# Graph network layer with edge aggregation, mean pooling and normalised three-layer MLP

A Trainium2 kernel in raw Bass, and a series of changes to it. Each change is traced through the code, then its result is given.

The kernel runs one program per engine inside a `Block`, and semaphores alone order the five programs. The sync queue loads rows, gpsimd gathers and scatters rows by index, the vector engine builds one-hot matrices and adds results, and the tensor engine multiplies rows by one-hots into PSUM banks. Edge sums collect in `VT` and `AT` through `pair`, `window` and `add_chunk`, with 77 chunks alternating between two window banks. `edge_part` then turns `VT` into a first-layer term, using two PSUM pairs in `E_ps` and the reciprocal counts that were broadcast into `Hs`. Finally `x` is reloaded as `X2`, the node sums are added, and three activated layers with batch statistics in `st` lead to the stored rows.

## The inputs

The reference program's inputs, by name, type and shape:

~~~text
x: float32 [12500, 64]
src: int32 [400000]
dst: int32 [400000]
edge_attr_64: float32 [400000, 64]
edge_weight: float32 [400000]
L0_gnn_W: float32 [64, 64]
L0_gnn_b: float32 [64]
L1_gnn_global_attr: float32 [512, 64]
L1_gnn_W1: float32 [192, 64]
L1_gnn_b1: float32 [64]
L1_gnn_W2: float32 [64, 64]
L1_gnn_b2: float32 [64]
L1_gnn_W3: float32 [64, 64]
L1_gnn_b3: float32 [64]
L1_gnn_g1: float32 [64]
L1_gnn_bt1: float32 [64]
L1_gnn_g2: float32 [64]
L1_gnn_bt2: float32 [64]
L1_gnn_g3: float32 [64]
L1_gnn_bt3: float32 [64]
~~~

## The kernel

This version passes the check below. Parts that the changes do not touch are left out, as marked.

~~~python
import concourse.bass as bass
from concourse import mybir
from contextlib import ExitStack
N = 12500
E = 400000
D = 64
P = 128
B = -(-N // P)
LAST = N - (B - 1) * P
NPAD = B * P
W = D + 1
T = 25
TT = E // P
CS = TT // T
ST = 5
KS = T // ST
KB = ST * B
UB = 5
HU = 7
HV = 16
HT = 15
HP = -(-(TT + T) // HT) * HT
HG = 42 * HT
HS = -(-HP // HG)
HR = HU * HT
HC = HV * HT
TG = 13
CA = 77
EG = CA * P * TG
TA = 18
NT = (E - EG) // P
NB = NT // TA
SPAN = 7
KEY = SPAN * B
KH = KEY // 2
RA = TA * SPAN
BI = 5
NI = CS // UB - 2
XB = 2
TB = BI * TA
RB = max(CA, NB)
UNIT = 1024
UT = UNIT // P
NU = -(-E // UNIT)
NL = 35
LR = 7
PPC = 7
NP = 2 * NL * PPC + LR
PR = 7
ON_ACT = (1, 3, 5, 8, 10, 12)
LEAD = 3
AHEAD = PPC - 5
CW = -(-TG // 3)
BY_ACT = [n % (2 * PPC) in ON_ACT for n in range(2 * PPC + LEAD)]
MADE = [BY_ACT[0:n + 1].count(BY_ACT[n]) for n in range(2 * PPC + LEAD)]
A_BANK = [(0, 1, 2, 5, 7)[n % 5] for n in range(30)] + [0, 1, 2, 5, 0, 1]
A_PREV = [max([m for m in range(n) if A_BANK[m] == A_BANK[n]], default=None) for n in range(2 * TA)]
LAST_7 = max(n for n in range(2 * TA) if A_BANK[n] == 7)
P_BANK = [(2, 3, 5, 6, 7)[j % 5] for j in range(2 * PPC)]
P_BACK = [min(d for d in range(1, 2 * PPC + 1) if P_BANK[(j - d) % (2 * PPC)] == P_BANK[j]) for j in range(2 * PPC)]
NG = 7
GB = B // NG
GC = GB * D
GP = GB // 2
COLS = B // 2 * P
BAD = P - LAST
H0 = 4 * P
H1 = GC - H0
OUTSIDE = 16384.0
EPS = 1e-5
assert HU * HV >= B and HT % ST == 0
assert CS * T == TT and TT * P == E and EG + NB * TA * P == E and RA <= P and NB == BI * NI + 1 + XB and TB <= P and TA % 3 == 0
assert UB * (NI + 2) == CS and UB == BI and NP - LR + 2 >= NU + B - 1 and 2 * NL + 6 < CA
assert 2 * PPC % LR == 0 and 2 * PPC % PR == 0 and not BY_ACT[0] and CA % 2 == 1
def gnn_kernel(nc, x, src, dst, ea, ew, w0, b0, gattr, w1, b1, w2, b2, w3, b3, g1, bt1, g2, bt2, g3, bt3, out):
    f32, bf16, f16, i32 = mybir.dt.float32, mybir.dt.bfloat16, mybir.dt.float16, mybir.dt.int32
    ALU, ACT, AX = mybir.AluOpType, mybir.ActivationFunctionType, mybir.AxisListType
# ... lines 78 to 85 left out
    h_tab = nc.dram_tensor("h_tab", [NPAD, D], f32).ap()
    sorted_d = nc.dram_tensor("sorted_d", [NU * UNIT, W], f32).ap()
    units_v = sorted_d.rearrange("(r j) d -> r (j d)", j=UT)
    base_d = nc.dram_tensor("base_d", [RB, 2], f32).ap()
    basei_d = nc.dram_tensor("basei_d", [RB, 2], i32).ap()
    cnt_d = nc.dram_tensor("cnt_d", [1, NPAD], f32).ap()
    rec_d = nc.dram_tensor("rec_d", [1, NPAD], f32).ap()
    ctx = ExitStack()
    with ctx:
        def sb(name, shape, dt=f32):
            return ctx.enter_context(nc.sbuf_tensor(name, shape, dt))
        def sem(name):
            return ctx.enter_context(nc.semaphore(name))
        VT = sb("VT", [P, (B + 1) * P])
        AT = sb("AT", [P, (B + 1) * P])
        Hs = sb("Hs", [P, B * D])
        S1 = sb("S1", [P, HP // 2 + 1 + UB * T * W])
        A = VT[:, 0:B * RA]
# ... lines 104 to 106 left out
        DB = (HU + HV) * HG // 2
        dst_all = AT[0:CA, DB:DB + P * TG].bitcast(i32)
        dst_rest = AT[0:NB, DB + P * TG:DB + P * TG + P * TA].bitcast(i32)
        EB = HP // 2 + 1
# ... lines 111 to 115 left out
        LB = 2 * TG * D + TG * P
        ld = S1[:, LB:LB + LR * UT * W].rearrange("p (q t w) -> p q t w", q=LR, t=UT)
        PB = LB + LR * UT * W
# ... lines 119 to 135 left out
        def pair_bufs(a):
            v = a.rearrange("p (k q n) -> p k q n", k=4, q=2)
            return v[:, 0], v[:, 1], v[:, 2], v[:, 3]
# ... lines 139 to 151 left out
        O = sb("O", [P, KS, KB], f16)
# ... lines 153 to 241 left out
        ln_r = sb("ln_r", [P, 2, GB])
        ln_q = sb("ln_q", [P, GB])
        eps_t = sb("eps_t", [P, 1])
        st = sb("st", [P, 16])
        bias = sb("bias", [P, 3])
        sums = sb("sums", [P, 16])
        PS = ctx.enter_context(nc.psum_tensor("PS", [P, 8 * 512], f32))
        def bank(n, width, parts_n=P):
            return PS[0:parts_n, n * 512:n * 512 + width]
        A_ps = [bank(n, KH) for n in A_BANK]
        rank_ps = [bank(4, KB), bank(7, KB)]
        MT_ps = [PS[n * D:(n + 1) * D, 5 * 512:5 * 512 + RA] for n in range(2)]
        MT_all = bank(5, RA)
        small_ps = PS[:, 3 * 512 + 448:3 * 512 + 464]
        M_ps = PS[0:RA, 3 * 512 + 128:3 * 512 + 192]
        aT_ps = bank(6, 5 * TB).rearrange("p (n t) -> p n t", t=TB)
        ab_ps = PS[0:RA, 6 * 512 + 5 * TB:6 * 512 + 5 * TB + BI]
        aw_ps = bank(3, P, D)
        iota_ps = bank(4, P)
        cnt_ps = bank(5, HC, HR)
        cntT_ps = bank(6, HU, HV * ST)
        ex_ps = bank(7, HV * ST, HU)
        tot_ps = PS[0:HU, 7 * 512 + 100:7 * 512 + 101]
        rb_ps = PS[0:HU, 7 * 512 + 102:7 * 512 + 103]
        row_ps = bank(4, (B + 1) * ST, 2)
        st_ps = PS[0:B, 6 * 512 + 20:6 * 512 + 22]
        cum_ps = PS[0:B, 6 * 512 + 16:6 * 512 + 17]
        beta_ps = bank(5, NP)
        dup_ps = bank(7, NP)
        win_ps = [bank(n, P) for n in (0, 1)]
        pair_ps = [bank(n, P, W) for n in P_BANK]
        f_ps = bank(7, P, D)
        T_ps = [PS[:, j * P:(j + 1) * P] for j in range(GP)]
        T_all = PS[:, 0:GC]
        V_ps = [PS[:, 1024 + j * P:1024 + (j + 1) * P] for j in range(GP)]
        V_all = PS[:, 1024:1024 + GC]
        Z_ps = [[bank(4, H0), bank(5, H1)], [bank(6, H0), bank(7, H1)]]
        E_ps = [[bank(5, H0), bank(6, H1)], [bank(2, H0), bank(3, H1)]]
        Y_ps = [PS[:, 0:GC], PS[:, 1024:1024 + GC]]
        s_in = sem("x_loaded")
        s_src = sem("src_loaded")
        s_w = sem("weights_loaded")
        s_da = sem("dst_loaded")
        s_zero = sem("zeros_ready")
        s_iota = sem("iotas_ready")
        s_const = sem("constants_ready")
        s_hi = sem("buckets_ready")
        s_hb = sem("buckets_narrowed")
        s_vb = sem("low_buckets_narrowed")
        s_hot = sem("digit_one_hots_ready")
        s_hp = sem("digit_one_hots_counted")
        s_cs2 = sem("streams_summed")
        s_ct = sem("digit_counts_product")
# ... lines 295 to 364 left out
        s_ep = sem("edge_part_product")
        s_em = sem("edge_part_ready")
        s_na = sem("node_sums_added")
        s_a1 = sem("first_layer_activated")
        s_fok = sem("extra_buffers_free")
        s_fl = sem("extra_edges_loaded")
# ... lines 371 to 389 left out
        s_y = sem("normed_ready")
        s_yT = sem("normed_transposed")
        s_o = sem("out_rows_ready")
        s_out = [sem("out_stored_even"), sem("out_stored_odd")]
        cuts = [2 + (2 * UB - 2) * i // NG for i in range(NG + 1)]
        block = ctx.enter_context(nc.Block())
        @block.sync
        def _(sp):
            def load_rows(c, q):
                sp.dma_start(src_c[:, q, :], src_v[:, ds(c * T, T)]).then_inc(s_es[q], 16)
                sp.dma_start(es[:, q, :, 0:D],
                             ea_v[:, ds(c * T * D, T * D)].rearrange("p (t d) -> p t d", d=D)).then_inc(s_es[q], 16)
            def load_x(to):
                sp.dma_start(to[:, 0:(B - 1) * D].rearrange("p (b d) -> p b d", d=D),
                             x[0:(B - 1) * P, :].rearrange("(b p) d -> p b d", p=P)).then_inc(s_in, 16)
                sp.dma_start(to[0:LAST, (B - 1) * D:B * D], x[(B - 1) * P:N, :]).then_inc(s_in, 16)
            def load_batches(g, b, nb):
                sp.wait_ge(s_ak, g)
                for n in range(3):
                    a = tile_v[n][ds(b * TA, nb * TA), :]
                    sp.dma_start(arow_i[0:nb * TA, n, :], a.bitcast(i32) if n == 2 else a).then_inc(s_al, 16)
            def load_chunk(c, q):
                for to, a in zip((gsrc_i, gdst_i, gew), chunk_of):
                    sp.dma_start(to[:, q, 0:TG], a[ds(c * P, P), :]).then_inc(s_gm[q], 16)
            def refill(c, q, rounds):
                sp.wait_ge(s_sc[q], 16 * T * rounds)
                load_rows(c, q)
            sp.dma_start(src_i, src_v).then_inc(s_src, 16)
            sp.wait_ge(s_zero, 1)
            sp.dma_start(units_v[E // UT:NU * P, :], zrow).then_inc(s_da, 16)
            load_x(X1)
            for n, w in enumerate((w0, w1[0:D, :], w1[D:2 * D, :], w2, w3)):
                for o in (0, D):
                    sp.dma_start(Wd[o:o + D, n, o:o + D], w).then_inc(s_w, 16)
            sp.dma_start(Wo[:, D:P], w1[D:2 * D, :]).then_inc(s_w, 16)
            with nc.allow_non_contiguous_dma(reason="columns of 64 values"):
                for n, v in enumerate((b1, b2, b3, g1, g2, g3, bt1, bt2, bt3)):
                    for o in (0, D):
                        sp.dma_start(vecs[o:o + D, n:n + 1], v.rearrange("(d o) -> d o", o=1)).then_inc(s_w, 16)
                sp.dma_start(gcol[:, :], gattr[0:1, :].rearrange("o d -> d o")).then_inc(s_w, 16)
            for o in (0, D):
                sp.dma_start(w1c[:, o:o + D], w1[2 * D:3 * D, :]).then_inc(s_w, 16)
            sp.dma_start(brow[:, :], b0.rearrange("(o d) -> o d", o=1).broadcast_to([P, D])).then_inc(s_w, 16)
            load_chunk(0, 0)
            load_chunk(1, 1)
            for n in range(3):
                a = tile_v[n][0:TA, :]
                sp.dma_start(arow_i[0:TA, n, :], a.bitcast(i32) if n == 2 else a).then_inc(s_al, 16)
            sp.wait_ge(s_vb, 1)
            sp.wait_ge(s_const, 1)
# ... lines 440 to 444 left out
            for i in range(NG):
                if 0 < i <= UB:
                    refill(UB + i - 1, i - 1, 1)
                sp.wait_ge(s_Hs, i + 2)
                sp.dma_start(hv[:, i * GB:(i + 1) * GB, :],
                             Hs[:, i * GC:(i + 1) * GC].rearrange("p (b d) -> p b d", d=D)).then_inc(s_Ho[i % 2], 16)
                if i == 1:
                    sp.wait_ge(s_bs, 1)
# ... lines 453 to 469 left out
            def load_unit(p, q):
                r = sp.value_load(tau_i[0:1, ds(p, 1)], min_val=0, max_val=(NU - 1) * P)
                sp.dma_start(ld[:, q, :, :].rearrange("p t w -> p (t w)"), units_v[ds(r, P), :]).then_inc(s_ld[q], 16)
            def next_unit(p, q):
                sp.wait_ge(s_pp, p - LR + 1)
                load_unit(p, q)
            def next_chunk(c, q):
                sp.wait_ge(s_wp, c + 1)
                load_chunk(c, q)
            for p in range(LR):
                load_unit(p, p)
            with sp.Fori(0, NL) as i:
                for j in range(2 * PPC):
                    if j % PPC == AHEAD + 1:
                        next_chunk(2 * i + 2 + j // PPC, j // PPC)
                    next_unit(2 * PPC * i + LR + j, j % LR)
            for c in range(2 * NL + 2, CA):
                next_chunk(c, c % 2)
                if c == 2 * NL + 2:
                    sp.wait_ge(s_vt, 1)
                    sp.dma_start(cnt_d, VT[D:W, 0:NPAD]).then_inc(s_cs, 16)
                    sp.wait_ge(s_cs, 16)
                    sp.dma_start(cnt_s[:, :], cnt_d.rearrange("o (p f) -> (o p) f", p=P)).then_inc(s_cl, 16)
                    sp.wait_ge(s_rc, 1)
                    sp.dma_start(rec_d.rearrange("o (p f) -> (o p) f", p=P), cnt_s[:, :]).then_inc(s_rs, 16)
                    sp.wait_ge(s_rs, 16)
                    with nc.allow_non_contiguous_dma(reason="one row for 64 partitions"):
                        for q in range(2):
                            sp.dma_start(Hs[q * D:(q + 1) * D, :].rearrange("p (j n) -> p j n", n=P),
                                         rec_d.rearrange("o (j q n) -> o q j n", q=2, n=P)[:, q].broadcast_to([D, B // 2, P])).then_inc(s_rl, 16)
            sp.wait_ge(s_zero, 2)
            load_x(X2)
            sp.wait_ge(s_wa, CA + 2)
            extra = sp.value_load(nf_i[0:1, 0:1], min_val=0, max_val=CS)
            with sp.If(extra > 0), sp.Fori(0, extra) as i:
                sp.wait_ge(s_fok, i + 1)
                for to, a in zip((gsrc_i, gdst_i, gew), all_v):
                    sp.dma_start(to[:, 0, :], a[ds(i * P, P), :]).then_inc(s_fl, 16)
            o_v = out[0:(B - 1) * P, :].rearrange("(b p) d -> p b d", p=P)
            for i in range(NG):
                sp.wait_ge(s_o, i + 1)
                rows = o_rows[:, i, :].rearrange("p (b d) -> p b d", d=D)
                nb = GB if i < NG - 1 else GB - 1
                sp.dma_start(o_v[:, i * GB:i * GB + nb, :], rows[:, 0:nb, :]).then_inc(s_out[i % 2], 16)
            sp.dma_start(out[(B - 1) * P:N, :], o_rows[0:LAST, NG - 1, GC - D:GC]).then_inc(s_out[(NG - 1) % 2], 16)
            sp.wait_ge(s_out[0], 16 * 5)
            sp.wait_ge(s_out[1], 16 * 3)
        @block.gpsimd
        def _(pool):
# ... lines 519 to 529 left out
            g.iota(slot_i, pattern=[[0, TA], [1, SPAN]], base=0, channel_multiplier=0).then_inc(s_iota, 1)
            def scatter(c, q, by_step=False):
                if not by_step:
                    pool.wait_ge(s_pos, c + 1)
# ... lines 534 to 541 left out
            def gather(c, q, rounds):
                pool.wait_ge(s_gm[q], 48 * rounds)
                pool.wait_ge(s_wp, c + 1)
                pool.sem_inc(s_pace, 1)
                for t in range(TG):
                    pool.indirect_dma_start(
                        out=gat[:, q, t * D:(t + 1) * D], out_offset=None, in_=h_tab,
                        in_offset=bass.IndirectOffsetOnAxis(ap=gsrc_i[:, q, t:t + 1], axis=0)).then_inc(s_g[q], 16)
# ... lines 550 to 562 left out
            gather(CA - 1, 0, CA // 2 + 1)
            pool.wait_ge(s_wa, CA + 2)
            extra = pool.value_load(nf_i[0:1, 0:1], min_val=0, max_val=CS)
            with pool.If(extra > 0), pool.Fori(0, extra) as i:
# ... lines 567 to 573 left out
        def _(act):
            def column(c, q, rounds):
                act.wait_ge(s_es[q], 32 * rounds)
                nc.scalar.activation(es[:, q, :, D], src_c[:, q, :], ACT.Identity, bias=ones[:, 0:1]).then_inc(s_col, 1)
            def square(n, xc, sq):
                act.wait_ge(s_xc, n + 1)
                nc.scalar.activation(sq, xc, ACT.Square).then_inc(s_sq, 1)
            def deviation(n, q):
                act.wait_ge(s_var, n + 1)
                nc.scalar.activation(ln_r[:, q, :], ln_v[:, q, :], ACT.Sqrt, bias=eps_t[:, :], scale=1.0 / D).then_inc(s_std, 1)
            def transposed_h(n, hT):
                act.wait_ge(s_hTp, n + 1)
                nc.scalar.copy(hT, T_all).then_inc(s_hTs, 1)
            def next_starts(m):
                act.wait_ge(s_R, m + 1)
                nc.scalar.copy(starts_r[:, :], rank_ps[KS % 2]).then_inc(s_nx, 1)
# ... lines 590 to 610 left out
            def tile_weights(b, k):
                for h in range(2):
                    act.wait_ge(s_ap, 2 * (TA * b + k) + h + 5)
                    nc.scalar.copy(A_out[:, h * (B // 2):(h + 1) * (B // 2), k * SPAN:(k + 1) * SPAN],
                                   A_ps[2 * k + h].rearrange("p (h d) -> p h d", d=SPAN)).then_inc(s_ke, 1)
            def batch_rows(b):
                act.wait_ge(s_Hd, b + 1)
                nc.scalar.copy(MT_sb[:, :], MT_all).then_inc(s_MT, 1)
            def batch_columns(b):
                act.wait_ge(s_Mp, b + 1)
                nc.scalar.copy(M_sb[0:RA, :], M_ps).then_inc(s_Ms, 1)
            def tiles(b, before):
                batch_rows(before)
                for k in range(TA):
                    tile_weights(b, k)
                    if k == 2:
                        batch_columns(before)
# ... lines 628 to 638 left out
            def pair(p, j, rounds):
                q = j % LR
                act.wait_ge(s_ld[q], 16 * rounds)
                nc.scalar.activation(nprel[:, MADE[j] % 2, :], ld[:, q, :, D], ACT.Identity, bias=bases2[:, ds(p, 1)], scale=-1.0)
                nc.scalar.drain()
                act.wait_ge(s_pa, p)
                for t in range(UT):
                    nc.scalar.activation(poh[j % PR][:, t * P:(t + 1) * P], iota_f[:, :], ACT.Abs,
                                         bias=nprel[:, MADE[j] % 2, t:t + 1])
                nc.scalar.drain()
                nc.scalar.activation(poh[j % PR], poh[j % PR], ACT.Relu, bias=ones[:, 0:1],
                                     scale=-1.0).then_inc(s_oha, 1)
            act.wait_ge(s_pt, 1)
            for j in range(LEAD):
                if BY_ACT[j]:
                    pair(j, j, 1)
            with act.Fori(0, NL) as i:
                for j in range(2 * PPC):
                    if BY_ACT[j + LEAD]:
                        pair(2 * PPC * i + j + LEAD, j + LEAD, 2 * PPC // LR * i + (j + LEAD) // LR + 1)
            act.wait_ge(s_b1, 1)
            def activate(to, z, n, col):
                return nc.scalar.activation(to, z, ACT.Relu, bias=bias[:, n:n + 1], accum_out=sums[:, col:col + 1])
            def activate_last(to, z, n, col):
                nc.scalar.activation(to[:, 0:H1 - BAD], z[:, 0:H1 - BAD], ACT.Relu, bias=bias[:, n:n + 1],
                                     accum_out=sums[:, col:col + 1])
                return nc.scalar.activation(to[0:D, H1 - BAD:H1], z[0:D, H1 - BAD:H1], ACT.Relu, bias=bias[0:D, n:n + 1],
                                            accum_out=sums[0:D, 15:16])
            def first_layer(i):
                for h in range(2):
                    act.wait_ge(s_z, 2 * i + h + 1)
                    (activate if 2 * i + h + 1 < 2 * NG else activate_last)(
                        Rl[:, i * GC + h * H0:i * GC + H0 + h * H1], Z_ps[0][h], 0, 2 * i + h).then_inc(s_a1, 1)
            square(NG, xc2[:, 0, :], sq2[:, 0, :])
            for i in range(NG):
                if i + 1 < NG:
                    q = (i + 1) % 2
                    square(NG + i + 1, xc2[:, q, :], sq2[:, q, :])
                deviation(NG + i, i % 2)
                if i:
                    first_layer(i - 1)
                transposed_h(NG + i, hT2[:, 0, :])
            first_layer(NG - 1)
            for n in range(3):
                if n:
                    act.wait_ge(s_wr, n)
                    for i in range(NG):
                        for h in range(2):
                            act.wait_ge(s_z, 2 * NG * n + 2 * i + h + 1)
                            (activate if 2 * i + h + 1 < 2 * NG else activate_last)(
                                Rl[:, i * GC + h * H0:i * GC + H0 + h * H1], Z_ps[i % 2][h], n, 2 * i + h).then_inc(s_r, 1)
                act.wait_ge(s_mean, n + 1)
                nc.scalar.activation(sq_s[:, 0:COLS - BAD], Rl[:, 0:COLS - BAD], ACT.Square, bias=st[:, 2:3],
                                     accum_out=st[:, 3:4])
                nc.scalar.activation(sq_s[0:D, COLS - BAD:COLS], Rl[0:D, COLS - BAD:COLS], ACT.Square,
                                     bias=st[0:D, 2:3], accum_out=st[0:D, 4:5]).then_inc(s_dev, 1)
                act.wait_ge(s_vs, n + 1)
                nc.scalar.activation(st[:, 7:8], st[:, 6:7], ACT.Sqrt, bias=eps_t[:, :], scale=1.0 / N).then_inc(s_sd, 1)
            act.wait_ge(s_bn, 3)
            for i in range(NG):
                if i >= 2:
                    act.wait_ge(s_yT, i - 1)
                nc.scalar.activation(hg2[:, i % 2, :], Rl[:, i * GC:(i + 1) * GC], ACT.Identity, bias=st[:, 11:12],
                                     scale=st[:, 9:10]).then_inc(s_y, 1)
        @block.vector
        def _(dve):
            V = nc.vector
            def fence():
                V.drain()
            def by_block(a):
                return a.rearrange("p (b d) -> p b d", d=D)
            V.memset(X1[:, (B - 1) * D:B * D], 0.0)
            V.memset(zrow, 0.0)
            V.memset(Wd[:, :, :], 0.0)
# ... lines 713 to 780 left out
            def one_hots(m):
                for k in range(KS):
                    V.tensor_tensor(O[:, k, :].rearrange("p (b s) -> p b s", s=ST),
                                    iota_r[:, :].rearrange("p (b s) -> p b s", s=ST),
                                    hi_b[:, ds(m * T + k * ST, ST)].unsqueeze(1).broadcast_to([P, B, ST]),
                                    ALU.is_equal).then_inc(s_O, 1)
            def ranks(m, q, n, freed=None, by_step=False, evicted=None):
                dve.wait_ge(s_L, m + 1)
                if evicted is not None:
# ... lines 790 to 884 left out
            def mean_and_centre(xg, xc):
                V.tensor_reduce(ln_s[:, :], by_block(xg), AX.X, ALU.add)
                fence()
                V.tensor_scalar(ln_m[:, :], ln_s[:, :], 1.0 / D, None, ALU.mult)
                fence()
                V.tensor_tensor(by_block(xc), by_block(xg), ln_m[:, :].unsqueeze(2).broadcast_to([P, GB, D]),
                                ALU.subtract).then_inc(s_xc, 1)
            def normalise(n, q, xc, sq, hg):
                dve.wait_ge(s_sq, n + 1)
                V.tensor_reduce(ln_v[:, q, :], by_block(sq), AX.X, ALU.add).then_inc(s_var, 1)
                scale(n, q, xc, hg)
            def scale(n, q, xc, hg):
                dve.wait_ge(s_std, n + 1)
                V.reciprocal(ln_q[:, :], ln_r[:, q, :])
                fence()
                V.scalar_tensor_tensor(out=by_block(hg), in0=by_block(xc), scalar=0.0,
                                       in1=ln_q[:, :].unsqueeze(2).broadcast_to([P, GB, D]),
                                       op0=ALU.max, op1=ALU.mult).then_inc(s_h, 1)
            def table_rows(i):
                dve.wait_ge(s_Hp, i + 1)
                V.tensor_tensor(by_block(Hs[:, i * GC:(i + 1) * GC]), by_block(V_all),
                                brow[:, :].unsqueeze(1).broadcast_to([P, GB, D]), ALU.add).then_inc(s_Hs, 1)
            dve.wait_ge(s_in, 32)
            dve.wait_ge(s_w, 16 * 33)
            mean_and_centre(X1[:, 0:GC], xc1[:, 0, :])
# ... lines 910 to 992 left out
            def columns(g, b, nb):
                dve.wait_ge(s_at, g + 1)
                V.tensor_copy(acol[:, :].rearrange("p (n t) -> p n t", t=TB)[:, :, 0:nb * TA], aT_ps[:, 0:2, 0:nb * TA])
                V.tensor_scalar(rown[0:RA, 0:nb], ab_ps[:, 0:nb], slot_of[0:RA, :], None, ALU.add)
                fence()
                V.tensor_tensor(rown[0:RA, 0:nb], rown[0:RA, 0:nb],
                                bases[0:RA, :].rearrange("p (c f) -> p f c", f=2)[:, 1, ds(b, nb)], ALU.subtract)
                fence()
            def add_batch(b):
                to = dve.value_load(bases_i[0:1, ds(2 * b + 1, 1)], min_val=0, max_val=N - 1)
                dve.wait_ge(s_aw, b + 1)
                a = AT[0:D, ds(to, P)]
                V.tensor_tensor(a, a, aw_ps, ALU.add)
# ... lines 1006 to 1040 left out
            def chunk_places(c, q, rounds):
                dve.wait_ge(s_gm[q], 48 * rounds)
                V.tensor_copy(drel[:, 0:TG], gdst_i[:, q, 0:TG])
                fence()
                V.tensor_scalar(drel[:, 0:TG], drel[:, 0:TG], bases[:, ds(2 * c, 1)], outs[:, :], ALU.subtract, ALU.add)
                fence()
                dve.wait_ge(s_wp, c + 2)
            def chunk_weights(q, t0, t1):
                for t in range(t0, t1):
                    last = V.tensor_scalar(S_oh[:, t * P:(t + 1) * P], iota_f[:, :], drel[:, t:t + 1], gew[:, q, t:t + 1],
                                           ALU.is_equal, ALU.mult)
                return last
            def chunk(c, q, rounds):
                chunk_places(c, q, rounds)
                chunk_weights(q, 0, TG).then_inc(s_S, 1)
            def chunk_place(c):
                return dve.value_load(bases_i[0:1, ds(2 * c, 1)], min_val=0, max_val=N - 1)
            def add_chunk(c, q, to):
                dve.wait_ge(s_wp, c + 3)
                a = AT[0:D, ds(to, P)]
                V.tensor_tensor(a, a, win_ps[q][0:D, :], ALU.add)
                fence()
                V.tensor_tensor(a, a, win_ps[q][D:P, :], ALU.add).then_inc(s_wa, 1)
            def pair(p, j, rounds):
                q = j % LR
                dve.wait_ge(s_ld[q], 16 * rounds)
                V.tensor_scalar(prel[:, MADE[j] % 2, :], ld[:, q, :, D], bases2[:, ds(p, 1)], None, ALU.subtract)
                fence()
                V.tensor_tensor(poh[j % PR].rearrange("p (t i) -> p t i", i=P),
                                iota_ps.unsqueeze(1).broadcast_to([P, UT, P]),
                                prel[:, MADE[j] % 2, :].unsqueeze(2).broadcast_to([P, UT, P]), ALU.is_equal).then_inc(s_oh, 1)
            def pair_place(p):
                return dve.value_load(beta_i[0:1, ds(p, 1)], min_val=0, max_val=NPAD)
            def add_pair(p, j, to):
                dve.wait_ge(s_pp, p + 1)
                a = VT[0:W, ds(to, P)]
                V.tensor_tensor(a, a, pair_ps[j % (2 * PPC)], ALU.add).then_inc(s_pa, 1)
# ... lines 1078 to 1083 left out
            with dve.Fori(0, NL) as i:
                p0 = 2 * PPC * i
                to = pair_place(p0)
                for j in range(2 * PPC):
# ... lines 1088 to 1092 left out
                    if j + 1 < 2 * PPC:
                        to = pair_place(p0 + j + 1)
                    if BY_ACT[j + LEAD]:
                        fence()
# ... lines 1097 to 1112 left out
            V.drain().then_inc(s_vt, 1)
            def edge_part(i):
                for h in range(2):
                    dve.wait_ge(s_ep, 2 * i + h + 1)
                    V.tensor_tensor(VT[:, 2 * i * GC + h * H0:2 * i * GC + H0 + h * H1], E_ps[i % 2][h],
                                    Hs[:, i * GC + h * H0:i * GC + H0 + h * H1], ALU.mult).then_inc(s_em, 1)
            for c in range(2 * NL + 1, CA):
                add_chunk(c - 1, (c - 1) % 2, chunk_place(c - 1))
                chunk(c, c % 2, c // 2 + 1)
                if c == 2 * NL + 1:
                    dve.wait_ge(s_cl, 16)
                    V.tensor_tensor(cnt_s[:, :], cnt_s[:, :], node_f[:, :], ALU.max)
                    fence()
                    V.reciprocal(cnt_s[:, :], cnt_s[:, :])
                    fence()
                    V.tensor_tensor(cnt_s[:, :], cnt_s[:, :], node_f[:, :], ALU.mult).then_inc(s_rc, 1)
                if c == 2 * NL + 3:
                    dve.wait_ge(s_rl, 32)
                    for i in range(2):
                        edge_part(i)
                if c == 2 * NL + 4:
                    for i in range(2, NG):
                        edge_part(i)
                    fence()
                    V.memset(X2[:, (B - 1) * D:B * D], 0.0)
                    V.drain().then_inc(s_zero, 1)
            add_chunk(CA - 1, 0, chunk_place(CA - 1))
            fence()
            extra = dve.value_load(nf_i[0:1, 0:1], min_val=0, max_val=CS)
            with dve.If(extra > 0), dve.Fori(0, extra) as i:
                dve.wait_ge(s_fl, 48 * i + 48)
                dve.wait_ge(s_fd, 16 * T * i + 16 * T)
                rows = xgat.rearrange("p (t d) -> p t d", d=D)
                V.tensor_tensor(rows, rows, gew[:, 0, :].unsqueeze(2).broadcast_to([P, T, D]), ALU.mult)
                V.tensor_copy(drel[:, :], gdst_i[:, 0, :])
                fence()
                with dve.Fori(0, B) as j:
                    dve.wait_ge(s_fm, i * B + j + 1)
                    V.tensor_tensor(Sx.rearrange("p (t i) -> p t i", i=P), iota_f[:, :].unsqueeze(1).broadcast_to([P, T, P]),
                                    drel[:, :].unsqueeze(2).broadcast_to([P, T, P]), ALU.is_equal).then_inc(s_fs, 1)
                    dve.wait_ge(s_fm, i * B + j + 2)
                    V.tensor_scalar(drel[:, :], drel[:, :], float(P), None, ALU.subtract)
                    a = AT[0:D, ds(j * P, P)]
                    V.tensor_tensor(a, a, f_ps, ALU.add)
                    fence()
                V.drain().then_inc(s_fok, 1)
            V.drain().then_inc(s_rest, 1)
            dve.wait_ge(s_in, 64)
            def centre(i):
                xg = X2[:, i * GC:(i + 1) * GC]
                dve.wait_ge(s_at2, i + 1)
                V.tensor_tensor(xg, xg, V_all, ALU.add).then_inc(s_na, 1)
                fence()
                mean_and_centre(xg, xc2[:, i % 2, :])
            centre(0)
            for i in range(NG):
                q = i % 2
                if i + 1 < NG:
                    centre(i + 1)
                dve.wait_ge(s_sq, NG + i + 1)
                V.tensor_reduce(ln_v[:, q, :], by_block(sq2[:, q, :]), AX.X, ALU.add).then_inc(s_var, 1)
                if i >= 2:
                    dve.wait_ge(s_hTp, NG + i - 1)
                scale(NG + i, q, xc2[:, q, :], hg2[:, q, :])
            for n in range(3):
                if n:
                    dve.wait_ge(s_r, 2 * NG * n)
                else:
                    dve.wait_ge(s_a1, 2 * NG)
                V.tensor_reduce(st[:, 0:1], sums[:, :], AX.X, ALU.add).then_inc(s_sum, 1)
                dve.wait_ge(s_tot, n + 1)
# ... lines 1184 to 1197 left out
                if n < 2:
                    V.tensor_scalar(Ws[:, :], Wd[:, 3 + n, :], st[:, 9:10], None, ALU.mult)
                    dve.wait_ge(s_bp, n + 1)
                    V.tensor_tensor(bias[:, n + 1:n + 2], small_ps[:, 4:5], vecs[:, n + 1:n + 2], ALU.add).then_inc(s_wr, 1)
            for i in range(NG):
                dve.wait_ge(s_yT, i + 1)
                V.tensor_tensor(o_rows[:, i, :], X2[:, i * GC:(i + 1) * GC], Y_ps[i % 2], ALU.add).then_inc(s_o, 1)
        @block.tensor
        def _(pe):
            mm = nc.tensor.matmul
            def transpose_h(hg):
                for j in range(GP):
                    last = nc.tensor.transpose(T_ps[j], hg[:, j * P:(j + 1) * P], ident[:, :])
                return last
            def table_product(i):
# ... lines 1213 to 1218 left out
                last.then_inc(s_Hp, 1)
            def starts_product(m, first=False):
                pe.wait_ge(s_O, KS * m + KS)
                if first:
# ... lines 1223 to 1239 left out
            pe.wait_ge(s_cs2, 1)
            mm(cntT_ps, csum[:, :], sel_u[:, :], start=True, stop=True).then_inc(s_ct, 1)
            pe.wait_ge(s_ctT, 1)
            mm(ex_ps, cntT[:, :], before[0:HV * ST, 0:HV * ST], start=True, stop=True)
            mm(tot_ps, cntT[:, :], ones[0:HV * ST, 0:1], start=True, stop=True).then_inc(s_ex, 1)
            pe.wait_ge(s_tu, 1)
            mm(rb_ps, before[0:HU, 0:HU], tot_u[:, 0:1], start=True, stop=True).then_inc(s_rb, 1)
            pe.wait_ge(s_ou, 1)
            for u in range(HU):
# ... lines 1249 to 1261 left out
            mm(st_ps[:, 0:1], orow[:, :].rearrange("p (b s) -> p b s", s=ST)[:, 0:B, 0], ones[0:1, 0:1], start=True, stop=True)
            mm(st_ps[:, 1:2], nrow[:, :], ones[0:1, 0:1], start=True, stop=True).then_inc(s_st, 1)
            pe.wait_ge(s_cn, 1)
            mm(cum_ps, before[0:B, 0:B], stf[:, 3:4], start=True, stop=True).then_inc(s_cu, 1)
            pe.wait_ge(s_cc, 1)
            mm(beta_ps, ones[0:B, :], c1, start=True, stop=True)
            mm(dup_ps, ones[0:B, :], c2, start=True, stop=True).then_inc(s_bp2, 1)
            pe.wait_ge(s_nw, 1)
            mm(small_ps[:, 6:7], ones[:, :], badf[:, 3:4], start=True, stop=True)
            mm(small_ps[:, 1:2], w1c[:, :], gcol[:, :], start=True, stop=True).then_inc(s_cum, 1)
            def transposed(g, nb):
                nt = nb * TA
                pe.wait_ge(s_ak, g + 1)
                mm(ab_ps[:, 0:nb], tile_of[0:nt, :], abatch[0:nt, 0:nb], start=True, stop=True)
                for n in range(5):
                    last = nc.tensor.transpose(aT_ps[:, n, 0:nt], arow[0:nt, n, :], ident[0:nt, 0:nt])
                last.then_inc(s_at, 1)
            def batch_columns(b):
                pe.wait_ge(s_MT, b + 1)
                mm(M_ps, MT_sb[:, :], fold[:, 0:D], start=True, stop=True).then_inc(s_Mp, 1)
            def batch_sum(b):
                pe.wait_ge(s_ro, b + 1)
                pe.wait_ge(s_Ms, b + 1)
                mm(aw_ps, M_sb[0:RA, :], roh[0:RA, :], start=True, stop=True).then_inc(s_aw, 1)
            def tiles(b, ranked, before=None, chunk=None):
                for k in range(TA):
# ... lines 1288 to 1306 left out
            def batch_rows(b, h0, h1):
                if h0 == 0:
                    pe.wait_ge(s_ke, 2 * TA * b + 2 * TA + 3)
                for h in range(h0, h1):
                    last = mm(MT_ps[h % 2], Hs[:, h * D:(h + 1) * D], A[:, h * RA:(h + 1) * RA], start=(h < 2), stop=(h >= B - 2))
                if h1 == B:
                    last.then_inc(s_Hd, 1)
# ... lines 1314 to 1331 left out
            def window(c, q, rounds):
                pe.wait_ge(s_S, c + 1)
                pe.wait_ge(s_g[q], 16 * TG * rounds)
                pe.wait_ge(s_wa, c + 1)
                for t in range(TG):
                    half = slice(t % 2 * D, t % 2 * D + D)
                    last = mm(win_ps[q][half, :], gat[:, q, t * D:(t + 1) * D], S_oh[:, t * P:(t + 1) * P],
                              start=(t < 2), stop=(t >= TG - 2))
                last.then_inc(s_wp, 1)
            def pair(p, j, made):
                pe.wait_ge(s_oha if BY_ACT[j] else s_oh, made)
                pe.wait_ge(s_pa, p + 6 - P_BACK[j % (2 * PPC)])
                for t in range(UT):
                    last = mm(pair_ps[j % (2 * PPC)], ld[:, j % LR, t, :], poh[j % PR][:, t * P:(t + 1) * P],
                              start=(t == 0), stop=(t == UT - 1))
                last.then_inc(s_pp, 1)
            pair(0, 0, 1)
            with pe.Fori(0, NL) as i:
                for j in range(2 * PPC):
                    pair(2 * PPC * i + j + 1, j + 1, BY_ACT[0:2 * PPC].count(BY_ACT[j + 1]) * i + MADE[j + 1])
                    if j % PPC == AHEAD - 1:
                        window(2 * i + j // PPC, j // PPC, i + 1)
            pair(2 * PPC * NL + 1, 1, BY_ACT[0:2 * PPC].count(BY_ACT[1]) * NL + MADE[1])
            def edge_part(i):
                ve = VT[0:D, i * GB * P:(i + 1) * GB * P].rearrange("p (j q n) -> p j q n", q=2, n=P)
                for h, (j0, j1) in enumerate(((0, H0 // P), (H0 // P, GP))):
                    if i >= 2:
                        pe.wait_ge(s_em, 2 * i + h - 3)
                    z = E_ps[i % 2][h].rearrange("p (j n) -> p j n", n=P)
                    mm(z, Wd[0:D, 2, :], ve[:, j0:j1, 0, :], start=True, stop=False)
                    mm(z, Wo[:, :], ve[:, j0:j1, 1, :], start=False, stop=True).then_inc(s_ep, 1)
            for c in range(2 * NL, CA):
                window(c, c % 2, c // 2 + 1)
                if c == 2 * NL + 2:
                    pe.wait_ge(s_vt, 1)
                    for i in range(2):
                        edge_part(i)
                if c == 2 * NL + 3:
                    for i in range(2, NG):
                        edge_part(i)
            extra = pe.value_load(nf_i[0:1, 0:1], min_val=0, max_val=CS)
            with pe.If(extra > 0), pe.Fori(0, extra) as i:
                with pe.Fori(0, B) as j:
                    pe.wait_ge(s_fs, i * B + j + 1)
                    for t in range(T):
                        last = mm(f_ps, xgat[:, t * D:(t + 1) * D], Sx[:, t * P:(t + 1) * P], start=(t == 0), stop=(t == T - 1))
                    last.then_inc(s_fm, 1)
            pe.wait_ge(s_rest, 1)
            def node_sums(i):
                for b in range(GB):
                    last = nc.tensor.transpose(V_all[:, b * D:(b + 1) * D], AT[0:D, (i * GB + b) * P:(i * GB + b + 1) * P],
                                               ident[0:D, 0:D])
                last.then_inc(s_at2, 1)
            def first_layer(i):
                pe.wait_ge(s_h, NG + i + 1)
                transpose_h(hg2[:, i % 2, :]).then_inc(s_hTp, 1)
                pe.wait_ge(s_hTs, NG + i + 1)
                for h in range(2):
                    if i:
                        pe.wait_ge(s_a1, 2 * i + h - 1)
                    mm(Z_ps[0][h], Wd[:, 1, :], hT2[:, 0, h * H0:H0 + h * H1], start=True, stop=False)
                    mm(Z_ps[0][h], ident[:, :], VT[:, 2 * i * GC + h * H0:2 * i * GC + H0 + h * H1],
                       start=False, stop=True).then_inc(s_z, 1)
            node_sums(0)
            pe.wait_ge(s_na, 1)
            node_sums(1)
            for i in range(NG):
                if i + 2 < NG:
                    pe.wait_ge(s_na, i + 2)
                    node_sums(i + 2)
                first_layer(i)
            for n in range(3):
                if n:
                    pe.wait_ge(s_wr, n)
                    for i in range(NG):
                        for h in range(2):
                            if i >= 2:
                                pe.wait_ge(s_r, 2 * NG * (n - 1) + 2 * i + h - 3)
                            mm(Z_ps[i % 2][h], Ws[:, :], Rl[:, i * GC + h * H0:i * GC + H0 + h * H1], start=True, stop=True).then_inc(s_z, 1)
                pe.wait_ge(s_sum, n + 1)
                mm(small_ps[:, 2:3], fold[:, :], st[:, 0:1], start=True, stop=True).then_inc(s_tot, 1)
                pe.wait_ge(s_vp, n + 1)
                mm(small_ps[:, 3:4], fold[:, :], st[:, 5:6], start=True, stop=True).then_inc(s_vtot, 1)
                if n < 2:
                    pe.wait_ge(s_bn, n + 1)
                    mm(small_ps[:, 4:5], Wd[:, 3 + n, :], st[:, 11:12], start=True, stop=True).then_inc(s_bp, 1)
            for i in range(NG):
                pe.wait_ge(s_y, i + 1)
                if i >= 2:
                    pe.wait_ge(s_o, i - 1)
                for j in range(GP):
                    last = nc.tensor.transpose(Y_ps[i % 2][:, j * P:(j + 1) * P], hg2[:, i % 2, j * P:(j + 1) * P], ident[:, :])
                last.then_inc(s_yT, 1)
_INS = ["x", "src", "dst", "edge_attr_64", "edge_weight", "L0_gnn_W", "L0_gnn_b", "L1_gnn_global_attr",
        "L1_gnn_W1", "L1_gnn_b1", "L1_gnn_W2", "L1_gnn_b2", "L1_gnn_W3", "L1_gnn_b3",
        "L1_gnn_g1", "L1_gnn_bt1", "L1_gnn_g2", "L1_gnn_bt2", "L1_gnn_g3", "L1_gnn_bt3"]
def kernel(**inputs):
# ... lines 1429 to 1433 left out
    for name in _INS:
        a = np.ascontiguousarray(inputs[name])
        arrays[f"in_{name}"] = a
        args.append(nc.dram_tensor(f"in_{name}", a.shape, mybir.dt.from_np(a.dtype), kind="ExternalInput").ap())
    out = nc.dram_tensor("out_0", (N, D), mybir.dt.float32, kind="ExternalOutput").ap()
# ... lines 1439 to 1442 left out
~~~

## The check

Each version is built for the chip and then run in the instruction-level simulator with its race detector on. The run must end, and the outputs must be finite and agree with the reference within bounds. A version can fail by a data race (a PSUM bank conflict among them), a semaphore race, a deadlock, NaN or inf, wrong values, a read of memory that it has not written, or a refusal by the build. The simulator fills memory that was never written with NaN and refuses most reads of bytes that still belong to an earlier tile.

## Change 1, to the kernel above

This one passes the check and is taken as given; some later changes start from it.

~~~diff
--- before.py
+++ after.py
@@ -59,6 +59,8 @@
 P_BANK = [(2, 3, 5, 6, 7)[j % 5] for j in range(2 * PPC)]
 P_BACK = [min(d for d in range(1, 2 * PPC + 1) if P_BANK[(j - d) % (2 * PPC)] == P_BANK[j]) for j in range(2 * PPC)]
 NG = 7
+EDGE_CHUNK = [2 * NL + 2 + i // 2 for i in range(NG)]
+XG = 4
 GB = B // NG
 GC = GB * D
 GP = GB // 2
~~~

## Change 2, on top of change 1

~~~diff
--- before.py
+++ after.py
@@ -281,6 +281,7 @@
         E_ps = [[bank(5, H0), bank(6, H1)], [bank(2, H0), bank(3, H1)]]
         Y_ps = [PS[:, 0:GC], PS[:, 1024:1024 + GC]]
         s_in = sem("x_loaded")
+        s_x2 = sem("x_of_first_groups_reloaded")
         s_src = sem("src_loaded")
         s_w = sem("weights_loaded")
         s_da = sem("dst_loaded")
@@ -401,9 +402,10 @@
                 sp.dma_start(src_c[:, q, :], src_v[:, ds(c * T, T)]).then_inc(s_es[q], 16)
                 sp.dma_start(es[:, q, :, 0:D],
                              ea_v[:, ds(c * T * D, T * D)].rearrange("p (t d) -> p t d", d=D)).then_inc(s_es[q], 16)
-            def load_x(to):
-                sp.dma_start(to[:, 0:(B - 1) * D].rearrange("p (b d) -> p b d", d=D),
-                             x[0:(B - 1) * P, :].rearrange("(b p) d -> p b d", p=P)).then_inc(s_in, 16)
+            def load_x(to, b0, b1, signal):
+                sp.dma_start(to[:, b0 * D:b1 * D].rearrange("p (b d) -> p b d", d=D),
+                             x[b0 * P:b1 * P, :].rearrange("(b p) d -> p b d", p=P)).then_inc(signal, 16)
+            def load_last_x(to):
                 sp.dma_start(to[0:LAST, (B - 1) * D:B * D], x[(B - 1) * P:N, :]).then_inc(s_in, 16)
             def load_batches(g, b, nb):
                 sp.wait_ge(s_ak, g)
@@ -419,7 +421,8 @@
             sp.dma_start(src_i, src_v).then_inc(s_src, 16)
             sp.wait_ge(s_zero, 1)
             sp.dma_start(units_v[E // UT:NU * P, :], zrow).then_inc(s_da, 16)
-            load_x(X1)
+            load_x(X1, 0, B - 1, s_in)
+            load_last_x(X1)
             for n, w in enumerate((w0, w1[0:D, :], w1[D:2 * D, :], w2, w3)):
                 for o in (0, D):
                     sp.dma_start(Wd[o:o + D, n, o:o + D], w).then_inc(s_w, 16)
@@ -499,8 +502,11 @@
                         for q in range(2):
                             sp.dma_start(Hs[q * D:(q + 1) * D, :].rearrange("p (j n) -> p j n", n=P),
                                          rec_d.rearrange("o (j q n) -> o q j n", q=2, n=P)[:, q].broadcast_to([D, B // 2, P])).then_inc(s_rl, 16)
+            sp.wait_ge(s_em, 2 * XG)
+            load_x(X2, 0, XG * GB, s_x2)
             sp.wait_ge(s_zero, 2)
-            load_x(X2)
+            load_x(X2, XG * GB, B - 1, s_in)
+            load_last_x(X2)
             sp.wait_ge(s_wa, CA + 2)
             extra = sp.value_load(nf_i[0:1, 0:1], min_val=0, max_val=CS)
             with sp.If(extra > 0), sp.Fori(0, extra) as i:
@@ -1130,11 +1136,10 @@
                     V.tensor_tensor(cnt_s[:, :], cnt_s[:, :], node_f[:, :], ALU.mult).then_inc(s_rc, 1)
                 if c == 2 * NL + 3:
                     dve.wait_ge(s_rl, 32)
-                    for i in range(2):
+                for i in range(NG):
+                    if EDGE_CHUNK[i] == c - 1:
                         edge_part(i)
-                if c == 2 * NL + 4:
-                    for i in range(2, NG):
-                        edge_part(i)
+                if EDGE_CHUNK[NG - 1] == c - 1:
                     fence()
                     V.memset(X2[:, (B - 1) * D:B * D], 0.0)
                     V.drain().then_inc(s_zero, 1)
@@ -1159,8 +1164,11 @@
                     fence()
                 V.drain().then_inc(s_fok, 1)
             V.drain().then_inc(s_rest, 1)
-            dve.wait_ge(s_in, 64)
             def centre(i):
+                if i == 0:
+                    dve.wait_ge(s_x2, 16)
+                if i == XG:
+                    dve.wait_ge(s_in, 64)
                 xg = X2[:, i * GC:(i + 1) * GC]
                 dve.wait_ge(s_at2, i + 1)
                 V.tensor_tensor(xg, xg, V_all, ALU.add).then_inc(s_na, 1)
@@ -1366,10 +1374,8 @@
                 window(c, c % 2, c // 2 + 1)
                 if c == 2 * NL + 2:
                     pe.wait_ge(s_vt, 1)
-                    for i in range(2):
-                        edge_part(i)
-                if c == 2 * NL + 3:
-                    for i in range(2, NG):
+                for i in range(NG):
+                    if EDGE_CHUNK[i] == c:
                         edge_part(i)
             extra = pe.value_load(nf_i[0:1, 0:1], min_val=0, max_val=CS)
             with pe.If(extra > 0), pe.Fori(0, extra) as i:
~~~

The change spreads the `edge_part` calls over chunks by `EDGE_CHUNK` and reloads the first `XG` groups of `X2` early, signalled on `s_x2`. Two things are to be checked: whether `s_em` at `2 * XG` proves that every earlier use of the bytes under those groups has ended, and whether each `edge_part` wait can be met given the order of `window`, `add_chunk` and `chunk`.

The line that places `X2` is left out. `X2` is used over `B * D` = 6272 columns, the width of `Hs`, and the clear of `X2`'s last block stands behind the `fence()` that closes `edge_part`'s reads of `Hs`, so the shared bytes are taken to be those of `Hs`. The broadcast into `Hs` is awaited on `s_rl` before `edge_part(0)`. Each vector `edge_part(i)` reads 896 columns of `Hs` and raises `s_em` twice, so 8 means groups 0 to 3 are done. The early load writes columns 0 to 3583; later groups read from 3584 on. `s_x2` carries one DMA, so 16 is its full count, and 64 is the total of the four loads on `s_in`. The reload is ordered on both sides.

`EDGE_CHUNK` is [72, 72, 73, 73, 74, 74, 75]. In trip c the tensor program runs `window(c)`, then products awaiting group i - 2. The vector program multiplies that group in its own trip c, behind `add_chunk(c - 1)` and `chunk(c)`, which need no window later than `window(c - 1)`. Its products came from tensor trip c - 1. Every wait looks backward and can be met.

Verdict: it passes the check.

Result: the version passed the check.

## Change 3, on top of change 1

~~~diff
--- before.py
+++ after.py
@@ -1130,11 +1130,10 @@
                     V.tensor_tensor(cnt_s[:, :], cnt_s[:, :], node_f[:, :], ALU.mult).then_inc(s_rc, 1)
                 if c == 2 * NL + 3:
                     dve.wait_ge(s_rl, 32)
-                    for i in range(2):
+                for i in range(NG):
+                    if EDGE_CHUNK[i] == c - 1:
                         edge_part(i)
-                if c == 2 * NL + 4:
-                    for i in range(2, NG):
-                        edge_part(i)
+                if EDGE_CHUNK[NG - 1] == c - 1:
                     fence()
                     V.memset(X2[:, (B - 1) * D:B * D], 0.0)
                     V.drain().then_inc(s_zero, 1)
~~~

The change makes the vector program run each `edge_part(i)` one chunk after `EDGE_CHUNK[i]`, while the tensor program keeps its two batches of products. Two things are to be checked: whether the `s_em` counts that the tensor program's `edge_part` awaits can be reached before its next `window`, and whether the `X2` memset and its `s_zero` signal still follow the last vector `edge_part`.

The tensor program still issues `edge_part(2)` to `edge_part(6)` together, behind `window(73)` and ahead of `window(74)`. Product i awaits `s_em` at `2 * i + h - 3`, so group 6 first awaits 9. `EDGE_CHUNK` is [72, 72, 73, 73, 74, 74, 75], so the vector program multiplies groups 0 and 1 at c = 73, 2 and 3 at c = 74, and 4 at c = 75. After c = 74, `s_em` stands at 8.

Trip c = 75 opens with `add_chunk(74)`, which waits `s_wp` at 77. There are 77 windows and `add_chunk(76)` waits for 79, so `s_wp` runs two above the finished windows; windows 0 to 73 give 76. The 77th count needs `window(74)`, queued behind `edge_part(6)`, which needs the ninth `s_em`, which needs vector `edge_part(4)`, queued behind `add_chunk(74)`. The circle is closed.

The memset sits under `EDGE_CHUNK[NG - 1] == c - 1`, at c = 76, after `edge_part(6)` and a `fence()`. Its order is right, but that trip is never reached.

Verdict: it deadlocks.

Result: the version deadlocked.

~~~text
DeadlockException: Deadlock detected!
simulate(): machine quiescent with 33 timeline(s) still parked — deadlock:
  core 0 I-10585: parked on DeviceAcquire { device: Engine { engine: PE, component: WAIT_STAGE }, role: OTHER, parts: DeviceParts { mask: 65535, mode: 0 } }
  core 0 I-10585: parked on SemWait { wait: SyncWait { sync_type: semaphore, id: 202, ant_name: Some("edge_part_ready"), wait_mode: sem_ge_imm, wait_value: Some(9), wait_reg: None }, receive_overhead_ns: 29 }
  core 0 I-10586: parked on DeviceAcquire { device: Engine { engine: PE, component: WAIT_STAGE }, role: OTHER, parts: DeviceParts { mask: 65535, mode: 0 } }
  core 0 I-10588: parked on DeviceAcquire { device: Engine { engine: PE, component: WAIT_STAGE }, role: OTHER, parts: DeviceParts { mask: 65535, mode: 0 } }
[cut]
~~~

## Change 4, on top of change 2

~~~diff
--- before.py
+++ after.py
@@ -281,7 +281,6 @@
         E_ps = [[bank(5, H0), bank(6, H1)], [bank(2, H0), bank(3, H1)]]
         Y_ps = [PS[:, 0:GC], PS[:, 1024:1024 + GC]]
         s_in = sem("x_loaded")
-        s_x2 = sem("x_of_first_groups_reloaded")
         s_src = sem("src_loaded")
         s_w = sem("weights_loaded")
         s_da = sem("dst_loaded")
@@ -402,9 +401,9 @@
                 sp.dma_start(src_c[:, q, :], src_v[:, ds(c * T, T)]).then_inc(s_es[q], 16)
                 sp.dma_start(es[:, q, :, 0:D],
                              ea_v[:, ds(c * T * D, T * D)].rearrange("p (t d) -> p t d", d=D)).then_inc(s_es[q], 16)
-            def load_x(to, b0, b1, signal):
+            def load_x(to, b0, b1):
                 sp.dma_start(to[:, b0 * D:b1 * D].rearrange("p (b d) -> p b d", d=D),
-                             x[b0 * P:b1 * P, :].rearrange("(b p) d -> p b d", p=P)).then_inc(signal, 16)
+                             x[b0 * P:b1 * P, :].rearrange("(b p) d -> p b d", p=P)).then_inc(s_in, 16)
             def load_last_x(to):
                 sp.dma_start(to[0:LAST, (B - 1) * D:B * D], x[(B - 1) * P:N, :]).then_inc(s_in, 16)
             def load_batches(g, b, nb):
@@ -421,7 +420,7 @@
             sp.dma_start(src_i, src_v).then_inc(s_src, 16)
             sp.wait_ge(s_zero, 1)
             sp.dma_start(units_v[E // UT:NU * P, :], zrow).then_inc(s_da, 16)
-            load_x(X1, 0, B - 1, s_in)
+            load_x(X1, 0, B - 1)
             load_last_x(X1)
             for n, w in enumerate((w0, w1[0:D, :], w1[D:2 * D, :], w2, w3)):
                 for o in (0, D):
@@ -503,9 +502,9 @@
                             sp.dma_start(Hs[q * D:(q + 1) * D, :].rearrange("p (j n) -> p j n", n=P),
                                          rec_d.rearrange("o (j q n) -> o q j n", q=2, n=P)[:, q].broadcast_to([D, B // 2, P])).then_inc(s_rl, 16)
             sp.wait_ge(s_em, 2 * XG)
-            load_x(X2, 0, XG * GB, s_x2)
+            load_x(X2, 0, XG * GB)
             sp.wait_ge(s_zero, 2)
-            load_x(X2, XG * GB, B - 1, s_in)
+            load_x(X2, XG * GB, B - 1)
             load_last_x(X2)
             sp.wait_ge(s_wa, CA + 2)
             extra = sp.value_load(nf_i[0:1, 0:1], min_val=0, max_val=CS)
@@ -676,7 +675,7 @@
                 for h in range(2):
                     act.wait_ge(s_z, 2 * i + h + 1)
                     (activate if 2 * i + h + 1 < 2 * NG else activate_last)(
-                        Rl[:, i * GC + h * H0:i * GC + H0 + h * H1], Z_ps[0][h], 0, 2 * i + h).then_inc(s_a1, 1)
+                        Rl[:, i * GC + h * H0:i * GC + H0 + h * H1], Z_ps[i % 2][h], 0, 2 * i + h).then_inc(s_a1, 1)
             square(NG, xc2[:, 0, :], sq2[:, 0, :])
             for i in range(NG):
                 if i + 1 < NG:
@@ -1165,10 +1164,8 @@
                 V.drain().then_inc(s_fok, 1)
             V.drain().then_inc(s_rest, 1)
             def centre(i):
-                if i == 0:
-                    dve.wait_ge(s_x2, 16)
-                if i == XG:
-                    dve.wait_ge(s_in, 64)
+                if i in (0, XG):
+                    dve.wait_ge(s_in, 48 if i == 0 else 80)
                 xg = X2[:, i * GC:(i + 1) * GC]
                 dve.wait_ge(s_at2, i + 1)
                 V.tensor_tensor(xg, xg, V_all, ALU.add).then_inc(s_na, 1)
@@ -1362,6 +1359,9 @@
                     if j % PPC == AHEAD - 1:
                         window(2 * i + j // PPC, j // PPC, i + 1)
             pair(2 * PPC * NL + 1, 1, BY_ACT[0:2 * PPC].count(BY_ACT[1]) * NL + MADE[1])
+            def busy_product(n):
+                for _ in range(n):
+                    mm(bank(4, 512), ident[:, :], Wd.rearrange("p n m -> p (n m)")[:, 0:512], start=True, stop=True)
             def edge_part(i):
                 ve = VT[0:D, i * GB * P:(i + 1) * GB * P].rearrange("p (j q n) -> p j q n", q=2, n=P)
                 for h, (j0, j1) in enumerate(((0, H0 // P), (H0 // P, GP))):
@@ -1377,6 +1377,8 @@
                 for i in range(NG):
                     if EDGE_CHUNK[i] == c:
                         edge_part(i)
+                if c < CA - 1:
+                    busy_product(6)
             extra = pe.value_load(nf_i[0:1, 0:1], min_val=0, max_val=CS)
             with pe.If(extra > 0), pe.Fori(0, extra) as i:
                 with pe.Fori(0, B) as j:
@@ -1391,14 +1393,16 @@
                                                ident[0:D, 0:D])
                 last.then_inc(s_at2, 1)
             def first_layer(i):
+                for h in range(2):
+                    if i >= 2:
+                        pe.wait_ge(s_a1, 2 * i + h - 3)
+                    mm(Z_ps[i % 2][h], ident[:, :], VT[:, 2 * i * GC + h * H0:2 * i * GC + H0 + h * H1],
+                       start=True, stop=False)
                 pe.wait_ge(s_h, NG + i + 1)
                 transpose_h(hg2[:, i % 2, :]).then_inc(s_hTp, 1)
                 pe.wait_ge(s_hTs, NG + i + 1)
                 for h in range(2):
-                    if i:
-                        pe.wait_ge(s_a1, 2 * i + h - 1)
-                    mm(Z_ps[0][h], Wd[:, 1, :], hT2[:, 0, h * H0:H0 + h * H1], start=True, stop=False)
-                    mm(Z_ps[0][h], ident[:, :], VT[:, 2 * i * GC + h * H0:2 * i * GC + H0 + h * H1],
+                    mm(Z_ps[i % 2][h], Wd[:, 1, :], hT2[:, 0, h * H0:H0 + h * H1],
                        start=False, stop=True).then_inc(s_z, 1)
             node_sums(0)
             pe.wait_ge(s_na, 1)
~~~

The change counts all `x` loads on `s_in`, with waits at 48 and 80, issues `busy_product(6)` after windows, and alternates `Z_ps` with the `VT` product first. Two things are to be checked: whether `s_in` at 48 proves that the load of the first `XG` groups of `X2` has landed, and whether all reads of `iota_ps` precede the writes of `busy_product` to bank 4.

`s_in` now counts five loads of 16 each: two into `X1` make 32, `load_x(X2, 0, XG * GB)` is meant to make 48, and the remaining two for `X2` make 80. The sync program issues the first `X2` load after `s_em` reaches 8 and the other two after `s_zero` reaches 2. Nothing between them waits for the first load to land, so all three can be in flight together.

The DMA page of the Trainium skill says that a transfer's increments come separately from up to 16 engines, and that a later transfer's increments can fill an earlier one's count. `centre(0)` waits for 48, only 16 above the `X1` total, while up to 48 further increments can be arriving. Increments from the later loads can meet it with part of columns 0 to 3583 not yet written. The wait at 80 is the full total and is sound.

For bank 4, the vector program's printed reader of `iota_ps` is `pair`. `window(71)` and later windows await one-hots made after the drain that raises `s_vt`; the `busy_product` behind `window(70)` rests on a chunk 70 made in lines left out. That place does not touch `s_in`, where the version breaks.

Verdict: it fails with a semaphore race.

Result: the version failed with a semaphore race.

~~~text
SemaphoreRace: DVE (I-6840) waits for semaphore $100 x_loaded >= 48, which can be met by SP (I-756) (incremented it to 48) and also by SP (I-759) (incremented it to 80): on hardware the wait may pass after either.
~~~

## Change 5, on top of change 2

~~~diff
--- before.py
+++ after.py
@@ -1136,10 +1136,11 @@
                     V.tensor_tensor(cnt_s[:, :], cnt_s[:, :], node_f[:, :], ALU.mult).then_inc(s_rc, 1)
                 if c == 2 * NL + 3:
                     dve.wait_ge(s_rl, 32)
-                for i in range(NG):
-                    if EDGE_CHUNK[i] == c - 1:
+                    for i in range(2):
                         edge_part(i)
-                if EDGE_CHUNK[NG - 1] == c - 1:
+                if c == 2 * NL + 4:
+                    for i in range(2, NG):
+                        edge_part(i)
                     fence()
                     V.memset(X2[:, (B - 1) * D:B * D], 0.0)
                     V.drain().then_inc(s_zero, 1)
~~~

The change returns the vector program's `edge_part` calls to two batches, while the tensor program keeps issuing its products by `EDGE_CHUNK`. Two things are to be checked: whether `s_em` at `2 * XG` still proves that the bytes under the first groups of `X2` are free, and whether every `s_ep` count the second batch awaits can be reached before the vector program makes its next `chunk`.

The vector program takes groups 0 and 1 at c = 73 and groups 2 to 6 at c = 74, in ascending order. Each `edge_part` raises `s_em` twice, after its reads of `Hs`, so a count of `2 * XG` = 8 still means that groups 0 to 3 are finished. The early load covers just those four groups, and this place holds.

`EDGE_CHUNK` is [72, 72, 73, 73, 74, 74, 75], so the tensor program issues groups 2 and 3 behind `window(73)`, 4 and 5 behind `window(74)`, and 6 behind `window(75)`. At c = 74 the vector program runs `chunk(74)`, bringing `s_S` to 75, and enters its batch. Groups 2 to 5 go through, and `s_ep` reaches 12.

Vector `edge_part(6)` then waits `s_ep` at 13. That count comes from a product queued behind `window(75)`, which waits `s_S` at 76. Only `chunk(75)` raises it, and that call belongs to the vector program's next trip, behind the waiting `edge_part(6)`. Each engine holds what the other needs, and neither moves again.

Verdict: it deadlocks.

Result: the version deadlocked.

~~~text
DeadlockException: Deadlock detected!
simulate(): machine quiescent with 19 timeline(s) still parked — deadlock:
  core 0 I-10605: parked on SemWait { wait: SyncWait { sync_type: semaphore, id: 182, ant_name: Some("chunk_one_hots_ready"), wait_mode: sem_ge_imm, wait_value: Some(76), wait_reg: None }, receive_overhead_ns: 12 }
  core 0 I-1776: parked on SemWait { wait: SyncWait { sync_type: semaphore, id: 184, ant_name: Some("chunk_added"), wait_mode: sem_ge_imm, wait_value: Some(79), wait_reg: None }, receive_overhead_ns: 8 }
  core 0 I-3503: parked on SemWait { wait: SyncWait { sync_type: semaphore, id: 149, ant_name: Some("centred"), wait_mode: sem_ge_imm, wait_value: Some(8), wait_reg: None }, receive_overhead_ns: 8 }
[cut]
~~~
